# A change to a kernel

A Trainium2 kernel in raw Bass. Each change is traced through the code before it is run; then its result is given, and at the end why.

## The inputs

The reference program's inputs, by name, type and shape:

~~~text
L0_attn_hidden_states: float32 [4, 256, 512]
L0_attn_Wq: float32 [4096, 512]
L0_attn_Wk: float32 [1024, 512]
L0_attn_Wv: float32 [1024, 512]
L0_attn_Wo: float32 [512, 4096]
L0_attn_Wg: float32 [4096, 512]
L0_attn_Win: float32 [32, 512]
L0_attn_dt_bias: float32 [32]
L0_attn_A_log_bias: float32 [32]
L0_attn_gnorm_w: float32 [128]
L0_ffn_router_weight: float32 [64, 512]
L0_ffn_router_bias: float32 [64]
L0_ffn_expert_bias: float32 [64, 512]
L1_attn_in_proj_w: float32 [18560, 512]
L1_attn_conv_w: float32 [10240, 1, 4]
L1_attn_conv_b: float32 [10240]
L1_attn_dt_bias: float32 [128]
L1_attn_A_log: float32 [128]
L1_attn_D: float32 [128]
L1_attn_norm_w: float32 [8192]
L1_attn_out_proj_w: float32 [512, 8192]
L1_ffn_A: float32 [64, 16, 512]
L1_ffn_B: float32 [64, 512, 16]
L1_ffn_Wr: float32 [64, 512]
~~~

## The kernel

This version passes the check below. Parts that the changes do not touch are left out, as marked.

~~~python
from contextlib import ExitStack, contextmanager
import numpy as np
import concourse.bass as bass
from concourse import mybir
F32, F32R, BF16 = mybir.dt.float32, mybir.dt.float32r, mybir.dt.bfloat16
ALU = mybir.AluOpType
ACT = mybir.ActivationFunctionType
AX = mybir.AxisListType
ds = bass.ds
P = 128
NB, SEQ, HID = 4, 256, 512
TOK = NB * SEQ
NT = TOK // P
KC = HID // P
SLAB = 512
HALF = TOK // 2
EPS = 1e-5
HEAD = 32
H0, KV0, D0 = 32, 8, 128
REP0 = H0 // KV0
H1, P1, N1, G1 = 128, 64, 128, 8
INTER = H1 * P1
GH1 = H1 // G1
HH1 = GH1 // 2
NE = 64
RANK = 16
NEG = -3.0e38
GATE_OUT = [("g", 0), ("g", 1), ("g", 2), ("g", 3), ("g", 4), ("o", 0), ("g", 5), ("o", 1),
            ("g", 6), ("o", 2), ("g", 7), ("o", 3), ("o", 4), ("o", 5), ("o", 6), ("o", 7)]
TURN = [4, 6, 8, 10, 11, 12, 13, 14]
YSLOT = [2, 4, 6, 8, 9, 10, 11, 12]
PAIR0 = [0, 1, 2, 3, 4, 5, 6, 7, 8, 9, 10, 10]
SCORE1 = [0, 2, 3, 4, 6, 8, 9, 10]
GRING = 5
def alone(eng):
    eng.nop(nofuse=True)
def before(t):
    if t >= GRING:
        return t - GRING
    return (t + GRING if t + GRING < NT else t) - NT
def bc(ap, shape):
    return ap.unsqueeze(len(shape) - 1).broadcast_to(shape)
@contextmanager
def joined(nc, K):
    with ExitStack() as K.mem:
        K.block = K.mem.enter_context(nc.Block())
        yield
class Core:
    pass
def build(nc, d, out):
    K = Core()
    with ExitStack() as ctx:
        K.sems = []
        def sem(name):
            s = ctx.enter_context(nc.semaphore(name))
            K.sems.append(s)
            return s
        def sb(name, shape, dt=F32):
            return ctx.enter_context(nc.sbuf_tensor(name, shape, dt))
# ... lines 60 to 70 left out
        def bank(name):
            return ctx.enter_context(nc.psum_tensor(name, [P, SLAB], F32))
        K.PJ = [bank("proj0"), bank("proj1")]
        K.PT = bank("turned")
        K.PD = bank("decay")
        K.PY = bank("core_y")
        K.PO = bank("core_o")
# ... lines 78 to 83 left out
        S = {n: sem(n) for n in SEMS}
        K.S = S
        setup_phase(nc, K, d)
        rows = [nc.dram_tensor(f"rows_{n}", s, BF16, kind="Internal").ap() for n, s in
                (("g0", (3, NB, H0, SEQ)), ("n0", (NB, 3 * H0, SEQ)), ("r0", (NB, 3 * H0, SEQ)),
                 ("g1", (3, P, TOK)), ("n1", (3 * P, TOK)))]
        bc_scratch = nc.dram_tensor("bc_scratch", (2 * G1 * N1, TOK), F32, kind="Internal").ap()
        with ExitStack() as mem:
            dt0 = mem.enter_context(nc.sbuf_tensor("dt0", [P, NT, P], F32))
# ... lines 93 to 96 left out
        with ExitStack() as mem:
            dt1 = mem.enter_context(nc.sbuf_tensor("dt1", [P, NT, P], F32))
            from_start = mem.enter_context(nc.sbuf_tensor("from_start", [P, NB, P], F32))
            to_end = mem.enter_context(nc.sbuf_tensor("to_end", [P, NB, P], F32))
            K.CW = mem.enter_context(nc.sbuf_tensor("conv_w", [P, (INTER + 2 * G1 * N1) // P, 4], F32))
            K.CB = mem.enter_context(nc.sbuf_tensor("conv_b", [P, (INTER + 2 * G1 * N1) // P], F32))
# ... lines 103 to 109 left out
        with joined(nc, K):
            gates = K.mem.enter_context(nc.sbuf_tensor("adapter_gates", [P, NT, NE], F32))
            norm_phase(nc, K, "d", d["w_r1"], True)
            router_phase(nc, K, d, 1, gates)
            adapter_phase(nc, K, d, gates, out)
SEMS = (
    ["loaded", "loaded2"]
    + [f"{n}_{v}" for v in "abcd" for n in ("stats", "aggr", "rs", "xn", "xnT", "xh", "xl")]
    + [f"{n}_{v}" for v in "01" for n in ("dt_ld", "dt_a", "dt_v", "dt_T", "dt_c", "dt_st")]
    + [f"{n}_{v}" for v in "01" for n in ("rt_ld", "rt_a", "rt_v", "rt_T", "rt_x")]
    + ["at_ld", "at_set", "at_rows", "at_ra", "at_rope", "at_sum", "at_qh", "at_vT", "at_v", "at_vTT", "at_xc", "at_pair", "at_e", "at_m",
       "at_mask", "at_y", "at_th", "at_gate", "at_yg", "at_sq", "at_ss", "at_p", "at_x", "at_rl"]
    + ["bc_ld", "bc_a", "bc_tap", "bc_th", "bc_p", "bc_cm", "bc_st0", "bc_st1", "bc_st2", "bc_st3"]
    + ["mx_ld", "mx_set", "mx_bc", "mx_row0", "mx_row1", "mx_a", "mx_tap", "mx_th", "mx_cm", "mx_hsT", "mx_pt", "mx_hs", "mx_o",
       "mx_pof", "mx_cb", "mx_bt", "mx_d", "mx_e", "mx_m", "mx_xc", "mx_hd", "mx_xd", "mx_y", "mx_yb", "mx_st",
       "mx_to", "mx_gth", "mx_gate", "mx_q", "mx_rs", "mx_acc0", "mx_acc1", "mx_x", "mx_p", "mx_sum", "mx_rl"]
    + ["ad_gate", "ad_st"]
)
def load_chunk(K, sp, n, c, src, width=SLAB):
    sp.wait_ge(K.lo_done, HEAD + KC * n + c - (KC - 1))
    sp.dma_start(K.RAW[c][:, 0:width], src).then_inc(K.raw_loaded[c], 16)
def split_hi(nc, K, act, n, par, c, last_unit, width=SLAB, scale=1.0):
    act.wait_ge(K.raw_loaded[c], HEAD + 16 * (n + 1))
    if c == 0:
        act.wait_ge(K.unit_done, HEAD + last_unit)
    if not isinstance(scale, float):
        alone(act)
    nc.scalar.activation(K.SH[par][:, c, 0:width], K.RAW[c][:, 0:width], ACT.Copy,
                         scale=scale).then_inc(K.hi_done, 1)
def split_lo(nc, K, dve, n, par, c, width=SLAB, scale=None):
    dve.wait_ge(K.hi_done, HEAD + KC * n + c + 1)
    hi = K.SH[par][:, c, 0:width].bitcast(F32)
    if scale is None:
        op = nc.vector.tensor_tensor(K.SL[par][:, c, 0:width], K.RAW[c][:, 0:width], hi, ALU.subtract)
    else:
        op = nc.vector.scalar_tensor_tensor(K.SL[par][:, c, 0:width], K.RAW[c][:, 0:width], scale, hi,
                                            ALU.mult, ALU.subtract)
    op.then_inc(K.lo_done, 1)
def unit(nc, K, pe, par, parts, wait_slab=None, wait_tile=None):
    if wait_slab is not None:
        pe.wait_ge(K.lo_done, HEAD + KC * (wait_slab + 1))
    if wait_tile is not None:
        pe.wait_ge(K.ot_lo, HEAD + wait_tile + 1)
    to = K.PJ[par] if isinstance(par, int) else par
    for c in range(KC):
        ah, al, bh, bl = parts(c)
        nc.tensor.matmul(to[:, 0:bh.shape[-1]], al, bh, start=(c == 0), stop=False)
        nc.tensor.matmul(to[:, 0:bh.shape[-1]], ah, bl, start=False, stop=False)
        mm = nc.tensor.matmul(to[:, 0:bh.shape[-1]], ah, bh, start=False, stop=(c == KC - 1))
    mm.then_inc(K.unit_done, 1)
def channel_parts(K, slot, block, half):
    def parts(c):
        a, b = slice(block * P, block * P + P), slice(half * HALF, half * HALF + HALF)
        return K.SH[slot][:, c, a], K.SL[slot][:, c, a], K.XTH[:, c, b], K.XTL[:, c, b]
    return parts
def token_parts(K, slot, t):
    def parts(c):
        a = slice(t * P, t * P + P)
        return K.XTH[:, c, a], K.XTL[:, c, a], K.SH[slot][:, c, :], K.SL[slot][:, c, :]
    return parts
def output_parts(K, slot, t):
    def parts(c):
        return K.OTH[t % 2][:, c, :], K.OTL[t % 2][:, c, :], K.SH[slot][:, c, :], K.SL[slot][:, c, :]
    return parts
def turn_tile(nc, K, pe, m, src, free, count):
    pe.wait_ge(K.y_ready, HEAD + m + 1)
    pe.wait_ge(free, HEAD + count)
    for r in range(KC):
        tr = nc.tensor.transpose(K.PT[:, r * P:(r + 1) * P], src[:, r * P:(r + 1) * P], K.ident[:, :])
    tr.then_inc(K.turned, 1)
def tile_hi(nc, K, act, m, t, out_unit):
    act.wait_ge(K.turned, HEAD + m + 1)
    act.wait_ge(K.unit_done, HEAD + out_unit)
    nc.scalar.activation(K.OTH[t % 2][:, :, :].rearrange("p r n -> p (r n)"), K.PT[:, :], ACT.Copy).then_inc(K.ot_hi, 1)
def tile_lo(nc, K, dve, m, t):
    dve.wait_ge(K.ot_hi, HEAD + m + 1)
    return nc.vector.tensor_tensor(K.OTL[t % 2][:, :, :].rearrange("p r n -> p (r n)"), K.PT[:, :],
                                   K.OTH[t % 2][:, :, :].rearrange("p r n -> p (r n)").bitcast(F32),
                                   ALU.subtract).then_inc(K.ot_lo, 1)
def setup_phase(nc, K, d):
    S = K.S
# ... lines 191 to 193 left out
        def _(sp):
            sp.sem_inc(S["loaded"], HEAD)
            sp.sem_inc(S["loaded2"], HEAD)
            for i, sem in enumerate((S["loaded"], S["loaded2"])):
                sp.dma_start(K.X[:, i * NT // 2:(i + 1) * NT // 2, :],
                             d["x"][i * HALF:(i + 1) * HALF, :].rearrange("(t p) n -> p t n", p=P)).then_inc(sem, 16)
            sp.dma_start(K.ident[:, :], d["ident"]).then_inc(S["loaded2"], 16)
            for s in rest[0::4]:
                sp.sem_inc(s, HEAD)
        @block.scalar
        def _(act):
            for s in rest[1::4]:
                act.sem_inc(s, HEAD)
        @block.tensor
        def _(pe):
            for s in rest[2::4]:
                pe.sem_inc(s, HEAD)
        @block.vector
        def _(dve):
            nc.vector.memset(K.mhalf[:, :], -0.5)
            for s in rest[3::4]:
                dve.sem_inc(s, HEAD)
def first_loads(K, sp, n, src, width):
    for c in range(KC):
        load_chunk(K, sp, n, c, src[:, c, :], width)
def first_hi(nc, K, act, n, last_unit, width):
    for c in range(KC):
        split_hi(nc, K, act, n, n % 2, c, last_unit, width=width)
def first_lo(nc, K, dve, n, width):
    for c in range(KC):
        split_lo(nc, K, dve, n, n % 2, c, width=width)
def stream_stats(nc, K, t, sem):
    nc.vector.bn_stats(K.st6[:, t, :], K.X[:, t, :]).then_inc(sem, 1)
def norm_phase(nc, K, v, src, stats_made):
    S = K.S
    stats, aggr, rs, xn, xnT, xh, xl = (S[f"{n}_{v}"] for n in ("stats", "aggr", "rs", "xn", "xnT", "xh", "xl"))
    N, U = K.slab, K.unit
    mem = K.mem
    ve = mem.enter_context(nc.sbuf_tensor(f"var_eps_{v}", [P, NT], F32))
    XN = [mem.enter_context(nc.sbuf_tensor(f"xn{i}_{v}", [P, HID], F32)) for i in range(4)]
# ... lines 234 to 236 left out
    def _(sp):
        first_loads(K, sp, N, src, P)
    @block.vector
    def _(dve):
        def lo(t):
            dve.wait_ge(xh, HEAD + t + 1)
            cols = slice(t * P, (t + 1) * P)
            nc.vector.tensor_tensor(K.XTL[:, :, cols], banks[t % 4][:, :].rearrange("p (c n) -> p c n", c=KC),
                                    K.XTH[:, :, cols].bitcast(F32), ALU.subtract).then_inc(xl, 1)
# ... lines 246 to 267 left out
    def _(pool):
        pool.wait_ge(aggr, HEAD + NT)
        alone(pool)
        nc.gpsimd.tensor_scalar(ve[:, :], K.mv[:, :, 1], EPS, None, ALU.add).then_inc(rs, 1)
        pool.wait_ge(rs, HEAD + 1)
        alone(pool)
        nc.gpsimd.tensor_tensor(K.rstd[:, :], ve[:, :], K.mhalf[:, :], ALU.pow).then_inc(rs, 1)
    @block.tensor
    def _(pe):
        if not stats_made:
            pe.wait_ge(S["loaded2"], HEAD + 32)
        for t in range(NT):
            pe.wait_ge(xn, HEAD + t + 1)
            pe.wait_ge(xl, HEAD + t - 3)
            for c in range(KC):
                tr = nc.tensor.transpose(banks[t % 4][:, c * P:(c + 1) * P], XN[t % 4][:, c * P:(c + 1) * P], K.ident[:, :])
            tr.then_inc(xnT, 1)
    @block.scalar
    def _(act):
        first_hi(nc, K, act, N, U, P)
        for t in range(NT):
            act.wait_ge(xnT, HEAD + t + 1)
            nc.scalar.activation(K.XTH[:, :, t * P:(t + 1) * P],
                                 banks[t % 4][:, :].rearrange("p (c n) -> p c n", c=KC), ACT.Copy).then_inc(xh, 1)
def decay_phase(nc, K, d, layer, rows, dtk, from_start, to_end, first, first_width):
    S = K.S
    ld, av, vv, tt, cc, st = (S[f"{n}_{layer}"] for n in ("dt_ld", "dt_a", "dt_v", "dt_T", "dt_c", "dt_st"))
    WIDE = TOK if layer else SEQ
    N, U = K.slab, K.unit
    mem = K.mem
    def sb(name, shape, dt=F32):
        return mem.enter_context(nc.sbuf_tensor(f"{name}_{layer}", shape, dt))
# ... lines 300 to 305 left out
    Z = 1 + (2 if layer else NB)
    LN = Z + 2
    def part_made(i, k):
        return LN + 1 + kinds * i + k + 1 + (2 if layer and i else 0)
    G_READY, R_READY = 10, 11
# ... lines 311 to 351 left out
    def _(act):
        first_hi(nc, K, act, N + 1, U, first_width)
        act.wait_ge(ld, HEAD + 32)
        nc.scalar.activation(ea[:, :], alog[:, :], ACT.Exp).then_inc(av, 1)
        for b in range(2 if layer else NB):
            half = b if layer else b // 2
# ... lines 358 to 365 left out
        act.wait_ge(vv, HEAD + 1)
        nc.scalar.activation(e[:, :], dd[:, :], ACT.Exp).then_inc(av, 1)
        act.wait_ge(vv, HEAD + 2)
        nc.scalar.activation(dd[:, :], w[:, :], ACT.Ln).then_inc(av, 1)
        act.wait_ge(av, HEAD + LN)
        nc.scalar.activation(R[:, :], dd[:, :], ACT.Exp, scale=-1.0).then_inc(av, 1)
        def out_of_psum(use, dst):
            for i in range(2):
                act.wait_ge(tt, HEAD + 2 * use + i + 1)
                src = K.PT[:, :].rearrange("p (t h) -> p t h", t=4)
                if layer == 0:
                    nc.scalar.activation(dst[:, i::2, 0:H0], K.PT[:, 0:P].rearrange("p (b h) -> p b h", b=NB),
                                         ACT.Copy).then_inc(cc, 1)
                elif dst is dtk:
                    nc.scalar.activation(dst[:, 4 * i:4 * i + 4, :], src, ACT.Copy).then_inc(cc, 1)
                else:
                    chunk = 1 if dst is from_start else 0
                    nc.scalar.activation(dst[:, 2 * i:2 * i + 2, :], src[:, chunk::2, :], ACT.Copy).then_inc(cc, 1)
        out_of_psum(0, dtk)
        for i in range(3):
# ... lines 386 to 388 left out
            if layer and i == 0:
                nc.scalar.activation(e[:, :], G[:, :], ACT.Exp).then_inc(av, 1)
                act.wait_ge(vv, HEAD + R_READY)
                nc.scalar.activation(w[:, :], R[:, :], ACT.Exp, scale=-1.0).then_inc(av, 1)
            elif layer:
                out_of_psum(i, from_start if i == 1 else to_end)
# ... lines 395 to 402 left out
        def step(op):
            nonlocal n
            n += 1
            op.then_inc(vv, 1)
            dve.wait_ge(vv, HEAD + n)
# ... lines 408 to 439 left out
def attention_phase(nc, K, d, rows, dtk):
    S = K.S
    N, U, T = K.slab, K.unit, K.tile
    SLOTS, OFF = 28, 12
# ... lines 444 to 452 left out
    PAIRS = len(pairs)
    with ExitStack() as mem:
        def sb(name, shape, dt=F32):
            return mem.enter_context(nc.sbuf_tensor(f"at_{name}", shape, dt))
        PS = [K.PO, mem.enter_context(nc.psum_tensor("at_scores", [P, SLAB], F32))]
        PD = [K.PD, mem.enter_context(nc.psum_tensor("at_decay", [P, SLAB], F32))]
        QH, QL = (sb(n, [P, REP0, TOK], F32R) for n in ("q_hi", "q_lo"))
        KH, KL = (sb(n, [P, TOK], F32R) for n in ("k_hi", "k_lo"))
# ... lines 461 to 464 left out
        XC = [sb(f"xc{i}", [P, REP0, D0]) for i in range(4)]
        EX = [sb(f"ex{i}", [P, REP0, P]) for i in range(2)]
        M = [sb(f"m{i}", [P, REP0, P]) for i in range(4)]
        GT = [sb(f"gate{i}", [P, SLAB]) for i in range(GRING)]
        SQ = [sb(f"sq{i}", [P, SLAB]) for i in range(2)]
# ... lines 470 to 474 left out
        RHS = sb("g_rows", [15, NB, REP0, SEQ], BF16)
        LHS = sb("j_rows", [15, 2, TOK], BF16)
# ... lines 477 to 479 left out
        def rotation(s):
            return s if s < 2 else s - 2
        def rotated(s, k, q):
            kind, i = units[s]
            return k[:, i * HALF:(i + 1) * HALF] if kind == "k" else q[:, i % 4, (i // 4) * HALF:(i // 4 + 1) * HALF]
        def load_slab(sp, n, kind, g, c):
            if kind == 0:
                load_chunk(K, sp, n, c, d["w_kv"][ds(g, 1), :, c, :].rearrange("g p n -> (g p) n"), 256)
            else:
                w = d[{1: "w_q", 2: "w_g", 3: "w_o"}[kind]]
                load_chunk(K, sp, n, c, w[ds(g, 1), :, c, :].rearrange("g p n -> (g p) n"))
# ... lines 491 to 590 left out
        def hi(act, n, g, j, c):
            u = U if (j == 0) else U + SLOTS * g + ended[j]
            split_hi(nc, K, act, n + j, (N + j) % 2, c, u, width=256 if j in (0, 4) else SLAB,
                     scale=gnorm[:, :] if j == 3 else 1.0)
        def lo(dve, n, j, c):
            split_lo(nc, K, dve, n + j, (N + j) % 2, c, width=256 if j in (0, 4) else SLAB,
                     scale=gnorm[:, :] if j == 3 else None)
        @block.scalar
        def _(act):
            act.wait_ge(S["at_set"], HEAD + 1)
            def round_(g, last):
                n, u, m = N + 4 * g, U + SLOTS * g, T + NT * g
                for s, (kind, i) in enumerate(units):
# ... lines 604 to 621 left out
                    for k in range(PAIRS):
                        if PAIR0[k] == r:
# ... lines 624 to 626 left out
                            if pairs[k][1] == 1:
                                nc.scalar.activation(ex, PD[k % 2][:, :], ACT.Exp).then_inc(S["at_e"], 1)
                            else:
                                nc.scalar.activation(ex, PD[k % 2][:, :], ACT.Relu, scale=-1.0).then_inc(S["at_rl"], 1)
                                act.wait_ge(S["at_rl"], HEAD + 8 * g + 2 * pairs[k][0] + (pairs[k][1] == 2) + 1)
                                nc.scalar.activation(ex, ex, ACT.Exp, scale=-1.0).then_inc(S["at_e"], 1)
                    if kind == "v":
                        act.wait_ge(K.unit_done, HEAD + u + s + 1)
                        act.wait_ge(S["at_vTT"], HEAD + 2 * g)
                        nc.scalar.activation(vT[:, i * HALF:(i + 1) * HALF], K.PJ[s % 2][:, :], ACT.Copy).then_inc(S["at_vT"], 1)
                    elif kind == "g":
                        act.wait_ge(K.unit_done, HEAD + u + s + 1)
                        act.wait_ge(K.turned, HEAD + m + before(i) + 1)
                        nc.scalar.activation(GT[i % GRING][:, :], K.PJ[s % 2][:, :], ACT.Tanh, scale=0.5).then_inc(S["at_th"], 1)
                    if 1 <= s < 13 and units[s - 1][0] in "kq":
                        q = rotation(s - 1)
# ... lines 643 to 648 left out
        def _(dve):
# ... lines 650 to 654 left out
            def round_(g, last):
                n, u, m = N + 4 * g, U + SLOTS * g, T + NT * g
                for s, (kind, i) in enumerate(units):
# ... lines 658 to 673 left out
                    for k in range(PAIRS):
                        if PAIR0[k] == r:
# ... lines 676 to 678 left out
                            nc.vector.tensor_tensor(M[k % 4][:, :, :].rearrange("p h n -> p (h n)"), PS[k % 2][:, :],
                                                    EX[k % 2][:, :, :].rearrange("p h n -> p (h n)"), ALU.mult).then_inc(S["at_m"], 1)
                    if kind == "k" or kind == "q":
                        q = rotation(s)
# ... lines 683 to 686 left out
                        A, B = (x.rearrange("p (b n) -> p b n", b=2) for x in (ropeA[q % 3][:, :], ropeB[q % 2][:, :]))
# ... lines 688 to 706 left out
        def _(pool):
            def round_(g):
                m = T + NT * g
                for s, (kind, i) in enumerate(units):
# ... lines 711 to 731 left out
                    for t in range(NT):
                        if YSLOT[t] - 2 == r:
                            pool.wait_ge(S["at_v"], HEAD + 2 * g + t // 4 + 1)
                            pool.wait_ge(S["at_y"], HEAD + (NT * g + (t - 2 if t % 2 == 0 else t - 3)))
                            alone(pool)
                            nc.gpsimd.tensor_tensor(XC[t % 4][:, :, :], V[:, t:t + 1, :].broadcast_to([P, REP0, D0]),
                                                    bc(dtk[:, t, ds(REP0 * g, REP0)], [P, REP0, D0]), ALU.mult).then_inc(S["at_xc"], 1)
                    if kind == "k" or kind == "q":
# ... lines 740 to 754 left out
def router_phase(nc, K, d, layer, gates):
    S = K.S
    ld, av, vv, tt, xs = (S[f"{n}_{layer}"] for n in ("rt_ld", "rt_a", "rt_v", "rt_T", "rt_x"))
    N, U = K.slab, K.unit
    mem = K.mem
    def sb(name, shape, dt=F32):
        return mem.enter_context(nc.sbuf_tensor(f"rt{layer}_{name}", shape, dt))
    bias = sb("bias", [P, 1])
    EB = sb("expert_bias", [P, HID])
# ... lines 764 to 769 left out
    banks = [K.PT, K.PO]
    banks4 = [K.PJ[0], K.PJ[1], K.PY, K.PD]
    block = K.block
    @block.sync
    def _(sp):
        if layer:
            first_loads(K, sp, N + 1, d["w_ab"][0], SLAB)
        if layer == 0:
            sp.dma_start(bias[:, :], d["router_bias"]).then_inc(ld, 16)
            for i in range(2):
                sp.dma_start(EB[i * NE:(i + 1) * NE, :], d["expert_bias"]).then_inc(ld, 16)
# ... lines 781 to 804 left out
    def _(act):
# ... lines 806 to 818 left out
        act.wait_ge(vv, HEAD + 2)
        nc.scalar.activation(E[:, :, :], LG[:, :, :], ACT.Exp).then_inc(av, 1)
        if layer == 0:
            act.wait_ge(tt, HEAD + 3)
            nc.scalar.activation(wT[:, :], K.PT[:, :], ACT.Copy).then_inc(av, 1)
            act.wait_ge(vv, HEAD + 13)
            for t in range(NT):
                nc.scalar.activation(K.X[:, t, :], K.X[:, t, :], ACT.Identity, bias=shift[:, t:t + 1],
                                     scale=gain[:, t:t + 1]).then_inc(av, 1)
    @block.vector
    def _(dve):
# ... lines 830 to 832 left out
        def step(op):
            nonlocal n
            n += 1
            op.then_inc(vv, 1)
            dve.wait_ge(vv, HEAD + n)
# ... lines 838 to 847 left out
        step(op)
        step(nc.vector.tensor_tensor(LG[:, :, :], LG[:, :, :], top[:, :, 0:1].broadcast_to([P, NT, NE]),
                                     ALU.subtract))
        if layer == 0:
# ... lines 852 to 890 left out
def conv_start(nc, act, acc, bankp, cw3, cb, inc):
    nc.scalar.activation(acc[:, :], bankp[:, :], ACT.Identity, bias=cb, scale=cw3).then_inc(inc, 1)
def conv_taps(nc, dve, acc, bankp, taps, tap, count):
    a = acc[:, :].rearrange("p (b n) -> p b n", b=2)
    x = bankp[:, :].rearrange("p (b n) -> p b n", b=2)
    for k in range(1, 4):
        if k > 1:
            dve.wait_ge(tap, HEAD + count + k - 1)
        nc.vector.scalar_tensor_tensor(a[:, :, k:], x[:, :, 0:SEQ - k], taps[3 - k], a[:, :, k:],
                                       ALU.mult, ALU.add).then_inc(tap, 1)
def bc_phase(nc, K, d, scratch):
    S = K.S
    N, U = K.slab, K.unit
    mem = K.mem
    acc = [mem.enter_context(nc.sbuf_tensor(f"bc_acc{i}", [P, HALF], F32)) for i in range(4)]
    th = [mem.enter_context(nc.sbuf_tensor(f"bc_th{i}", [P, HALF], F32)) for i in range(2)]
# ... lines 907 to 911 left out
        def load(k):
            for c in range(KC):
                load_chunk(K, sp, N + k, c, d["w_bc"][k, :, c, :])
# ... lines 915 to 926 left out
    def _(pe):
        with pe.Fori(0, 2) as i:
            for j in range(2):
                for u in range(8):
                    pe.wait_ge(S["bc_tap"], HEAD + 3 * (16 * i + 8 * j + u - 3))
                    unit(nc, K, pe, banks[u % 4], channel_parts(K, (N + j) % 2, u % 4, u // 4), wait_slab=N + 2 * i + j)
# ... lines 933 to 968 left out
    def _(pool):
        with pool.Fori(0, 2) as i:
            for u in range(0, 16, 2):
                n = 16 * i + u
                pool.wait_ge(S["bc_th"], HEAD + n + 1)
                pool.wait_ge(S["bc_cm"], HEAD + n)
                alone(pool)
                a, w = acc[u % 4][:, :], th[u % 2][:, :]
                nc.gpsimd.tensor_tensor(w, w, a, ALU.mult).then_inc(S["bc_p"], 1)
                pool.wait_ge(S["bc_p"], HEAD + 8 * i + u // 2 + 1)
                alone(pool)
                nc.gpsimd.tensor_tensor(a, w, a, ALU.add).then_inc(S["bc_cm"], 1)
    K.slab += 4
    K.unit += 32
def mixer_phase(nc, K, d, rows, scratch, dtk, from_start, to_end):
    S = K.S
    N, U, T = K.slab, K.unit, K.tile
    SLOTS, OFF = 24, 8
# ... lines 987 to 993 left out
    HW = HH1 * P1
    POOL_SILU = 6
    gain = 1.0 / (INTER // G1)
    with ExitStack() as mem:
        def sb(name, shape, dt=F32):
            return mem.enter_context(nc.sbuf_tensor(f"mx_{name}", shape, dt))
        PD = [K.PD, mem.enter_context(nc.psum_tensor("mx_decay1", [P, SLAB], F32))]
        XB = [K.PJ[0], PD[1], K.PJ[1], K.PY, PD[1], K.PJ[0], K.PJ[1], K.PY]
        HS = sb("HS", [P, NT, HW])
        ACC = sb("ACC", [P, NT, HID])
        BT, CT = sb("BT", [P, TOK]), sb("CT", [P, TOK])
        CBM = sb("CBM", [P, NT, P])
        BK = sb("BK", [P, NB, N1])
        acc = [sb(f"acc{i}", [P, HALF]) for i in range(3)]
        th = sb("th", [P, HALF])
        EX = [sb(f"ex{i}", [P, 4, P]) for i in range(2)]
        M = [sb(f"m{i}", [P, 4, P]) for i in range(4)]
        XCH = [sb(f"xch{i}", [P, HH1, P1]) for i in range(2)]
        XD, TO, ST = sb("xd", [P, HH1, P1]), sb("to", [P, HW]), sb("st", [P, HW])
        HD = [sb(f"hd{i}", [P, HW]) for i in range(2)]
        acc.append(HD[1])
        TH = [th, TO]
        GT = [sb(f"gate{i}", [P, SLAB]) for i in range(GRING)]
        K.OTH = [sb(f"oth{i}", [P, KC, P], F32R) for i in range(2)]
        K.OTL = [sb(f"otl{i}", [P, KC, P], F32R) for i in range(2)]
        RHS = [sb(f"g_rows{i}", [15, HH1, SEQ], BF16) for i in range(2)]
        LHS = [sb(f"j_rows{i}", [15, 2, SEQ], BF16) for i in range(2)]
        tri = sb("tri", [P, P])
        DB, NW = sb("DB", [P, H1]), sb("NW", [P, INTER // P])
# ... lines 1023 to 1025 left out
        def whole(ap):
            return ap.rearrange("g p n -> (g p) n")
        @block.sync
        def _(sp):
            def slab(q, j):
                w = d[("w_x", "w_gate", "w_out")[j % 3]]
                for c in range(KC):
                    load_chunk(K, sp, N + 3 * q + j, c, whole(w[ds(q + (j == 3), 1), :, c, :]))
            def row_loads(q, b):
                i = b % 2
                sp.wait_ge(S["mx_d"], HEAD + 16 * q + 4 * b - 4)
                sp.dma_start(RHS[i][0:3, :, :], G3[:, ds(HH1 * q, HH1), b * SEQ:(b + 1) * SEQ]).then_inc(S[f"mx_row{i}"], 16)
                for k in range(2):
                    sp.dma_start(LHS[i][3:15, k, :], N3[ds(3 * HH1 * q + 12 * k, 12), b * SEQ:(b + 1) * SEQ]).then_inc(S[f"mx_row{i}"], 16)
# ... lines 1040 to 1064 left out
        def _(pe):
            def product(q, s, t):
                b = t // 2
                pe.wait_ge(S["mx_m"], HEAD + 16 * q + 2 * t + 2)
                pe.wait_ge(S["mx_xc"], HEAD + NT * q + t + 1)
                pe.wait_ge(S["mx_yb"], HEAD + NT * q + t)
# ... lines 1071 to 1076 left out
                if t % 2 == 0:
                    pe.wait_ge(S["mx_xd"], HEAD + NB * q + b + 1)
                    pe.wait_ge(S["mx_to"], HEAD + NB * q + b)
                    nc.tensor.matmul(K.PO[:, :], BK[:, b, :], XD[:, :, :], start=True, stop=True).then_inc(S["mx_o"], 1)
                else:
                    pe.wait_ge(S["mx_st"], HEAD + NB * q + b + 1)
                    nc.tensor.matmul(K.PO[:, :], CT[:, t * P:(t + 1) * P], ST[:, :], start=True, stop=True).then_inc(S["mx_pof"], 1)
            def half(g, s):
                q = 2 * g + s
                n, m = N + 3 * q, T + NT * q
                for sl, (kind, i) in enumerate(units):
# ... lines 1088 to 1101 left out
                    if s == 0 and sl in (4, 6):
                        i4 = (sl - 4) // 2
                        pe.wait_ge(S["mx_bc"], HEAD + 32 * (g + 1))
                        if i4 == 0:
                            pe.wait_ge(S["mx_to"], HEAD + NB * q)
                        pe.wait_ge(S["mx_cb"], HEAD + 2 * g + i4)
                        for k in range(4):
# ... lines 1109 to 1114 left out
                            tr = nc.tensor.transpose(K.PO[:, b * P:(b + 1) * P], BT[:, 2 * b * P:(2 * b + 1) * P], K.ident[:, :])
                        tr.then_inc(S["mx_a"], 1)
                    if r in YSLOT:
                        t = YSLOT.index(r)
                        if s == 0 and t == 0:
                            pe.wait_ge(S["mx_bt"], HEAD + g + 1)
                        product(q, s, t)
                    if r in SCORE1:
                        t = SCORE1.index(r)
                        b = t // 2
                        pe.wait_ge(S[f"mx_row{b % 2}"], HEAD + 96 * q + 48 * (b // 2 + 1))
                        for k in range(2):
                            pe.wait_ge(S["mx_e"], HEAD + 16 * q + 2 * t + k - 1)
                            if t == 0 and k == 1:
                                pe.wait_ge(S["mx_tap"], HEAD + 3 * (NT * q + 5))
                            cols = slice((t % 2) * P, (t % 2 + 1) * P)
                            nc.tensor.matmul(PD[k][:, :], LHS[b % 2][:, k, cols], RHS[b % 2][:, 4 * k:4 * k + 4, cols],
                                             start=True, stop=True).then_inc(S["mx_d"], 1)
                    pk, pi = units[sl - 2]
                    if sl in (0, 2):
                        pe.wait_ge(S["mx_acc1" if s == 0 else "mx_acc0"], HEAD + (NT * g + (7 if sl == 0 else 8) - (NT if s == 0 else 0)))
                    elif sl == 1:
                        pe.wait_ge(S["mx_e"], HEAD + 16 * q)
                    elif sl == 3:
                        pe.wait_ge(S["mx_yb"], HEAD + NT * q)
                    elif sl < 10:
                        pe.wait_ge(S["mx_tap"], HEAD + 3 * (NT * q + (1, 0, 2, 3, 5, 6)[sl - 4] + 1))
                    elif pk == "g":
                        pe.wait_ge(S["mx_gate"], HEAD + NT * q + pi + 1)
                    else:
                        pe.wait_ge(S["mx_acc0" if s == 0 else "mx_acc1"], HEAD + NT * g + pi + 1)
                    slot, w = (N + s + slab_of[kind]) % 2, n + slab_of[kind]
                    if kind == "x":
                        unit(nc, K, pe, XB[i], channel_parts(K, slot, i % 4, i // 4), wait_slab=w)
                    elif kind == "g":
# ... lines 1150 to 1155 left out
        def channel_scale(q, j, c):
            return NW[:, ds(4 * q + c, 1)] if j == 2 else None
        @block.scalar
        def _(act):
            act.wait_ge(S["mx_set"], HEAD + 1)
            def half(g, s, last):
                q = 2 * g + s
                n, u0, m = N + 3 * q, U + SLOTS * q, T + NT * q
                for sl, (kind, i) in enumerate(units):
                    r = sl - OFF
                    for j, c in split.get(sl, []):
                        if last and s == 1 and j == 3:
                            continue
                        w = channel_scale(q, j, c)
                        split_hi(nc, K, act, n + j, (N + s + j) % 2, c, u0 + ended[j], scale=1.0 if w is None else w)
                    if r in TURN:
                        t = TURN.index(r)
                        prev = u0 + out_slot[t - 2] + 1 if t >= 2 else u0 - SLOTS + out_slot[t + 6] + 1
                        tile_hi(nc, K, act, m + t, t, prev)
                        if s == 0 and t == 0:
                            act.wait_ge(S["mx_rs"], HEAD + 3 * NT * g)
                        act.wait_ge(S["mx_q"], HEAD + NT * q + t)
                        act.wait_ge(S["mx_cm"], HEAD + NT * (q + 1))
                        nc.scalar.activation(TH[0][:, :], GT[t % GRING][:, :], ACT.Square,
                                             accum_out=SSQ[:, s, t:t + 1]).then_inc(S["mx_q"], 1)
                    if 4 <= sl < 12:
                        u = sl - 4
# ... lines 1183 to 1185 left out
                                             K.PT[:, :].rearrange("p (t n) -> p t n", t=4), ACT.Copy).then_inc(S["mx_hs"], 1)
                    if s == 0 and sl == 8:
                        act.wait_ge(S["mx_a"], HEAD + 3 * g + 3)
                        nc.scalar.activation(BK[:, :, :].rearrange("p b n -> p (b n)"), K.PO[:, :], ACT.Copy).then_inc(S["mx_bt"], 1)
                    if r in YSLOT and YSLOT.index(r) % 2 == 0:
                        b = YSLOT.index(r) // 2
                        act.wait_ge(S["mx_o"], HEAD + NB * q + b + 1)
                        nc.scalar.activation(ST[:, :], K.PO[:, :], ACT.Copy).then_inc(S["mx_st"], 1)
                    if r in SCORE1:
                        t = SCORE1.index(r)
                        for k in range(2):
                            act.wait_ge(S["mx_d"], HEAD + 16 * q + 2 * t + k + 1)
                            act.wait_ge(S["mx_m"], HEAD + 16 * q + 2 * t + k - 1)
                            ex = EX[k][:, :, :].rearrange("p h n -> p (h n)")
                            nc.scalar.activation(ex, PD[k][:, :], ACT.Relu, scale=-1.0).then_inc(S["mx_rl"], 1)
                            act.wait_ge(S["mx_rl"], HEAD + 16 * q + 2 * t + k + 1)
                            nc.scalar.activation(ex, ex, ACT.Exp, scale=-1.0).then_inc(S["mx_e"], 1)
                    if kind == "x":
                        act.wait_ge(K.unit_done, HEAD + u0 + sl + 1)
                        act.wait_ge(S["mx_hsT"], HEAD + NT * q + max(sl - 3, 0))
                        if i == 3:
                            act.wait_ge(K.y_ready, HEAD + m)
                        blk = 4 * q + i % 4
                        alone(act)
                        conv_start(nc, act, acc[sl % 4], XB[i], K.CW[:, ds(blk, 1), 3], K.CB[:, ds(blk, 1)], S["mx_p"])
                    elif kind == "g":
                        act.wait_ge(K.unit_done, HEAD + u0 + sl + 1)
                        act.wait_ge(K.turned, HEAD + m + before(i) + 1)
                        nc.scalar.activation(GT[i % GRING][:, :], K.PJ[sl % 2][:, :], ACT.Tanh, scale=0.5).then_inc(S["mx_gth"], 1)
                    elif s == 0:
                        act.wait_ge(K.unit_done, HEAD + u0 + sl + 1)
                        act.wait_ge(S["mx_x"], HEAD + NT * g)
                        nc.scalar.activation(ACC[:, i, :], K.PJ[sl % 2][:, :], ACT.Copy).then_inc(S["mx_acc0"], 1)
                    if 1 <= sl < 9:
                        act.wait_ge(S["mx_tap"], HEAD + 3 * (NT * q + sl))
                        act.wait_ge(S["mx_cm"], HEAD + NT * q + sl - 2)
                        if sl == 1:
                            act.wait_ge(S["mx_q"], HEAD + NT * q)
                        if sl == 2:
                            act.wait_ge(S["mx_sum"], HEAD + NB * q)
                        nc.scalar.activation(TH[(sl - 1) % 2][:, :], acc[(sl - 1) % 4][:, :], ACT.Tanh).then_inc(S["mx_th"], 1)
            with act.Fori(0, G1 - 1) as g:
# ... lines 1228 to 1232 left out
        def _(dve):
# ... lines 1234 to 1238 left out
            def half(g, s, last):
                q = 2 * g + s
                n, u0, m = N + 3 * q, U + SLOTS * q, T + NT * q
                for sl, (kind, i) in enumerate(units):
                    r = sl - OFF
                    for j, c in split.get(sl, []):
                        if last and s == 1 and j == 3:
                            continue
                        split_lo(nc, K, dve, n + j, (N + s + j) % 2, c, scale=channel_scale(q, j, c))
                    if r in TURN:
                        tile_lo(nc, K, dve, m + TURN.index(r), TURN.index(r))
                    if s == 0 and sl in (4, 6):
                        i4 = (sl - 4) // 2
                        dve.wait_ge(S["mx_a"], HEAD + 3 * g + i4 + 1)
                        nc.vector.tensor_tensor(CBM[:, 4 * i4:4 * i4 + 4, :], K.PO[:, :].rearrange("p (t n) -> p t n", t=4),
                                                tri[:, :].unsqueeze(1).broadcast_to([P, 4, P]), ALU.mult).then_inc(S["mx_cb"], 1)
                    if r in YSLOT:
                        t = YSLOT.index(r)
# ... lines 1257 to 1260 left out
                        if t % 2:
                            dve.wait_ge(S["mx_pof"], HEAD + NB * q + b + 1)
                            dve.wait_ge(K.y_ready, HEAD + m + t - 2 + 1)
                            if t == 1:
                                dve.wait_ge(S["mx_cm"], HEAD + NT * (q + 1))
                            nc.vector.tensor_tensor(TO[:, :].rearrange("p (h n) -> p h n", h=HH1), K.PO[:, :].rearrange("p (h n) -> p h n", h=HH1),
                                                    bc(from_start[:, b, ds(HH1 * q, HH1)], [P, HH1, P1]), ALU.mult).then_inc(S["mx_to"], 1)
                    if r in SCORE1:
                        t = SCORE1.index(r)
                        for k in range(2):
                            dve.wait_ge(S["mx_e"], HEAD + 16 * q + 2 * t + k + 1)
                            dve.wait_ge(S["mx_y"], HEAD + NT * q + t - 1)
                            nc.vector.tensor_tensor(M[(2 * t + k) % 4][:, :, :], EX[k][:, :, :],
                                                    CBM[:, t:t + 1, :].broadcast_to([P, 4, P]), ALU.mult).then_inc(S["mx_m"], 1)
                    if kind == "x":
                        dve.wait_ge(S["mx_p"], HEAD + NT * q + i + 1)
                        blk = 4 * q + i % 4
                        conv_taps(nc, dve, acc[sl % 4], XB[i], [K.CW[:, ds(blk, 1), k] for k in range(3)], S["mx_tap"], 3 * (NT * q + i))
                    if 1 + POOL_SILU <= sl < 9:
                        dve.wait_ge(S["mx_th"], HEAD + NT * q + sl)
                        dve.wait_ge(S["mx_cm"], HEAD + NT * q + sl - 1)
                        a = acc[(sl - 1) % 4][:, :]
                        nc.vector.scalar_tensor_tensor(a, TH[(sl - 1) % 2][:, :], 1.0, a, ALU.add, ALU.mult).then_inc(S["mx_cm"], 1)
                    if kind == "g":
                        dve.wait_ge(S["mx_gth"], HEAD + NT * q + i + 1)
                        nc.vector.scalar_tensor_tensor(GT[i % GRING][:, :], GT[i % GRING][:, :], 1.0, K.PJ[sl % 2][:, :],
                                                       ALU.add, ALU.mult).then_inc(S["mx_gate"], 1)
                    elif kind == "o" and s == 1:
                        dve.wait_ge(K.unit_done, HEAD + u0 + sl + 1)
                        dve.wait_ge(S["mx_acc0"], HEAD + NT * g + i + 1)
                        nc.vector.tensor_tensor(ACC[:, i, :], K.PJ[sl % 2][:, :], ACC[:, i, :], ALU.add).then_inc(S["mx_acc1"], 1)
                        dve.wait_ge(S["mx_acc1"], HEAD + NT * g + i + 1)
                        dve.wait_ge(S["mx_rs"], HEAD + 3 * (NT * g + i + 1))
                        nc.vector.scalar_tensor_tensor(K.X[:, i, :], ACC[:, i, :], R1[:, i:i + 1], K.X[:, i, :],
                                                       ALU.mult, ALU.add).then_inc(S["mx_x"], 1)
                        if last:
                            dve.wait_ge(S["mx_x"], HEAD + NT * g + i + 1)
                            stream_stats(nc, K, i, S["stats_d"])
            with dve.Fori(0, G1 - 1) as g:
# ... lines 1300 to 1304 left out
        def _(pool):
            pool.wait_ge(S["mx_ld"], HEAD + 64)
            def half(g, s):
# ... lines 1308 to 1310 left out
                for sl in range(SLOTS):
# ... lines 1312 to 1321 left out
                    if r in YSLOT:
# ... lines 1323 to 1325 left out
                        if t % 2:
                            pool.wait_ge(S["mx_to"], HEAD + NB * q + b + 1)
                            alone(pool)
                            nc.gpsimd.tensor_tensor(HD[t % 2][:, :], HD[t % 2][:, :], TO[:, :], ALU.add).then_inc(S["mx_sum"], 1)
                            pool.wait_ge(S["mx_sum"], HEAD + NB * q + b + 1)
                        pool.wait_ge(S["mx_gate"], HEAD + NT * q + t + 1)
                        alone(pool)
                        nc.gpsimd.tensor_tensor(GT[t % GRING][:, :], GT[t % GRING][:, :], HD[t % 2][:, :], ALU.mult).then_inc(K.y_ready, 1)
                    if s == 1 and r in TURN:
                        t = TURN.index(r)
                        pool.wait_ge(S["mx_q"], HEAD + NT * q + t + 1)
                        alone(pool)
                        nc.gpsimd.tensor_tensor(ms[:, t:t + 1], SSQ[:, 0, t:t + 1], SSQ[:, 1, t:t + 1], ALU.add).then_inc(S["mx_rs"], 1)
                        pool.wait_ge(S["mx_rs"], HEAD + 3 * (NT * g + t) + 1)
                        alone(pool)
                        nc.gpsimd.tensor_scalar(ms[:, t:t + 1], ms[:, t:t + 1], gain, 4 * EPS, ALU.mult, ALU.add).then_inc(S["mx_rs"], 1)
                        pool.wait_ge(S["mx_rs"], HEAD + 3 * (NT * g + t) + 2)
                        pool.wait_ge(S["mx_x"], HEAD + NT * g)
                        alone(pool)
                        nc.gpsimd.tensor_tensor(R1[:, t:t + 1], ms[:, t:t + 1], K.mhalf[:, 0:1], ALU.pow).then_inc(S["mx_rs"], 1)
                    if r in SCORE1:
                        t = SCORE1.index(r)
# ... lines 1348 to 1371 left out
def adapter_phase(nc, K, d, gates, out):
    S = K.S
    N, U, T = K.slab, K.unit, K.tile
    SLOTS = 16
# ... lines 1376 to 1380 left out
    def sb(name, shape, dt=F32):
        return mem.enter_context(nc.sbuf_tensor(f"ad_{name}", shape, dt))
    GT = [sb(f"gate{i}", [P, SLAB]) for i in range(GRING)]
# ... lines 1384 to 1388 left out
    def _(sp):
        for j in range(1, 4):
            for c in range(KC):
                load_chunk(K, sp, N + j, c, d["w_ab"][j, :, c, :])
        for t in range(NT):
            sp.wait_ge(S["ad_gate"], HEAD + NT + t + 1)
            sp.dma_start(out[t * P:(t + 1) * P, :], K.X[:, t, :]).then_inc(S["ad_st"], 16)
        sp.wait_ge(S["ad_st"], HEAD + 16 * NT)
# ... lines 1397 to 1415 left out
    def _(act):
        for h in range(2):
            n, u0, m = N + 2 * h, U + SLOTS * h, T + NT * h
            for s, (kind, i) in enumerate(GATE_OUT):
                if s in split and not (h == 1 and split[s][0] == 2):
                    j, c = split[s]
                    split_hi(nc, K, act, n + j, (N + j) % 2, c, u0 + ended[j])
                if s in TURN:
                    t = TURN.index(s)
                    prev = u0 + out_slot[t - 2] + 1 if t >= 2 else u0 - SLOTS + out_slot[t + 6] + 1
                    tile_hi(nc, K, act, m + t, t, prev if h or t >= 2 else U)
# ... lines 1427 to 1447 left out
def slabs(w):
    n, rows = w.shape[0] // SLAB, SLAB
    return w.reshape(n, rows, KC, P).transpose(0, 3, 2, 1)
def narrow(w):
    return w.reshape(w.shape[0], KC, P).transpose(2, 1, 0)
def output_slabs(w):
    return w.T.reshape(w.shape[1] // SLAB, KC, P, HID).transpose(0, 2, 1, 3)
def layout(a):
# ... lines 1456 to 1466 left out
    return {
# ... lines 1468 to 1475 left out
        "w_dt0": np.tile(narrow(a["L0_attn_Win"]), (1, 1, P // H0)), "dt_bias0": np.tile(a["L0_attn_dt_bias"], P // H0).reshape(-1, 1),
        "a_log0": np.tile(a["L0_attn_A_log_bias"], P // H0).reshape(-1, 1), "gnorm": a["L0_attn_gnorm_w"].reshape(-1, 1),
        "w_r0": np.tile(narrow(a["L0_ffn_router_weight"]), (1, 1, P // NE)), "router_bias": np.tile(a["L0_ffn_router_bias"], P // NE).reshape(-1, 1),
# ... lines 1479 to 1483 left out
        "conv_b": a["L1_attn_conv_b"].reshape(conv_dim // P, P).T,
        "D": np.broadcast_to(a["L1_attn_D"], (P, H1)), "norm_w": a["L1_attn_norm_w"].reshape(INTER // P, P).T,
        "w_r1": np.tile(narrow(a["L1_ffn_Wr"]), (1, 1, P // NE)),
        "w_ab": _adapters(a["L1_ffn_A"], a["L1_ffn_B"]),
    }
def _adapters(A, B):
    sa = slabs(A.reshape(NE * RANK, HID))
    sb = B.transpose(0, 2, 1).reshape(2, KC, P, HID).transpose(0, 2, 1, 3)
    return np.stack([sa[0], sb[0], sa[1], sb[1]])
def kernel(**inputs):
    import concourse.bacc as bacc
    from concourse.bass_utils import run_bass_kernel_spmd
    arrays = {f"in_{k}": np.ascontiguousarray(v) for k, v in layout({k: np.asarray(v) for k, v in inputs.items()}).items()}
    nc = bacc.Bacc("TRN2", target_bir_lowering=False, num_devices=1)
    d = {k[3:]: nc.dram_tensor(k, v.shape, mybir.dt.from_np(v.dtype), kind="ExternalInput").ap() for k, v in arrays.items()}
    out = nc.dram_tensor("out_0", (TOK, HID), F32, kind="ExternalOutput").ap()
    build(nc, d, out)
    r = run_bass_kernel_spmd(nc, [arrays], core_ids=[0])
    return r.results[0]["out_0"].reshape(NB, SEQ, HID)
~~~

## The check

Each version is built for the chip and then run in the instruction-level simulator with its race detector on. The run must end, and the outputs must be finite and agree with the reference within bounds. A version can fail by a data race, a semaphore race, a deadlock, NaN or inf, wrong values, a read of memory that it has not written, or a refusal by the build. The simulator fills memory that was never written with NaN and refuses most reads of bytes that still belong to an earlier tile.

## Change 1, to the kernel above

~~~diff
--- before.py
+++ after.py
@@ -1006,7 +1006,6 @@
         BK = sb("BK", [P, NB, N1])
         acc = [sb(f"acc{i}", [P, HALF]) for i in range(3)]
         th = sb("th", [P, HALF])
-        EX = [sb(f"ex{i}", [P, 4, P]) for i in range(2)]
         M = [sb(f"m{i}", [P, 4, P]) for i in range(4)]
         XCH = [sb(f"xch{i}", [P, HH1, P1]) for i in range(2)]
         XD, TO, ST = sb("xd", [P, HH1, P1]), sb("to", [P, HW]), sb("st", [P, HW])
@@ -1124,7 +1123,7 @@
                         b = t // 2
                         pe.wait_ge(S[f"mx_row{b % 2}"], HEAD + 96 * q + 48 * (b // 2 + 1))
                         for k in range(2):
-                            pe.wait_ge(S["mx_e"], HEAD + 16 * q + 2 * t + k - 1)
+                            pe.wait_ge(S["mx_m"], HEAD + 16 * q + 2 * t + k - 1)
                             if t == 0 and k == 1:
                                 pe.wait_ge(S["mx_tap"], HEAD + 3 * (NT * q + 5))
                             cols = slice((t % 2) * P, (t % 2 + 1) * P)
@@ -1134,7 +1133,7 @@
                     if sl in (0, 2):
                         pe.wait_ge(S["mx_acc1" if s == 0 else "mx_acc0"], HEAD + (NT * g + (7 if sl == 0 else 8) - (NT if s == 0 else 0)))
                     elif sl == 1:
-                        pe.wait_ge(S["mx_e"], HEAD + 16 * q)
+                        pe.wait_ge(S["mx_m"], HEAD + 16 * q)
                     elif sl == 3:
                         pe.wait_ge(S["mx_yb"], HEAD + NT * q)
                     elif sl < 10:
@@ -1195,11 +1194,9 @@
                         t = SCORE1.index(r)
                         for k in range(2):
                             act.wait_ge(S["mx_d"], HEAD + 16 * q + 2 * t + k + 1)
-                            act.wait_ge(S["mx_m"], HEAD + 16 * q + 2 * t + k - 1)
-                            ex = EX[k][:, :, :].rearrange("p h n -> p (h n)")
-                            nc.scalar.activation(ex, PD[k][:, :], ACT.Relu, scale=-1.0).then_inc(S["mx_rl"], 1)
+                            nc.scalar.activation(PD[k][:, :], PD[k][:, :], ACT.Relu, scale=-1.0).then_inc(S["mx_rl"], 1)
                             act.wait_ge(S["mx_rl"], HEAD + 16 * q + 2 * t + k + 1)
-                            nc.scalar.activation(ex, ex, ACT.Exp, scale=-1.0).then_inc(S["mx_e"], 1)
+                            nc.scalar.activation(PD[k][:, :], PD[k][:, :], ACT.Exp, scale=-1.0).then_inc(S["mx_e"], 1)
                     if kind == "x":
                         act.wait_ge(K.unit_done, HEAD + u0 + sl + 1)
                         act.wait_ge(S["mx_hsT"], HEAD + NT * q + max(sl - 3, 0))
@@ -1270,7 +1267,7 @@
                         for k in range(2):
                             dve.wait_ge(S["mx_e"], HEAD + 16 * q + 2 * t + k + 1)
                             dve.wait_ge(S["mx_y"], HEAD + NT * q + t - 1)
-                            nc.vector.tensor_tensor(M[(2 * t + k) % 4][:, :, :], EX[k][:, :, :],
+                            nc.vector.tensor_tensor(M[(2 * t + k) % 4][:, :, :], PD[k][:, :].rearrange("p (h n) -> p h n", h=4),
                                                     CBM[:, t:t + 1, :].broadcast_to([P, 4, P]), ALU.mult).then_inc(S["mx_m"], 1)
                     if kind == "x":
                         dve.wait_ge(S["mx_p"], HEAD + NT * q + i + 1)
~~~

### Trace

1. The diff, hunk by hunk.
 - Hunk 1 drops the two SBUF tiles `EX`, [128, 4, 128] fp32 each.
 - Hunk 2: the score matmul into `PD[k]` waits on `mx_m` instead of `mx_e`, with the same count 16q+2t+k-1.
 - Hunk 3: the PE unit at `sl == 1` waits on `mx_m` 16q instead of `mx_e` 16q.
 - Hunk 4: ScalarE runs Relu and Exp in place in `PD[k]` and loses its `mx_m` wait.
 - Hunk 5: the DVE product reads `PD[k]`, viewed as [128, 4, 128], in place of `EX[k]`.

2. Hunk 1. Every printed use of the mixer's `EX` is in hunks 4 and 5, and both are rewritten. The attention phase has its own `EX`. Parts of `mixer_phase` are left out, so an unprinted use cannot be examined. SBUF use falls by 4 KiB per partition, so space is no concern.

3. Hunk 2: does the matmul overwrite a bank still in use? `PD[k]` at index n = 2t+k was last used at n-2. DVE increments `mx_m` once per product in order, so 16q+2t+k-1 means indices up to 2t+k-2 are complete.
 - q=0, t=0, k=0: HEAD-1, met at once, and no mixer score precedes it. k=1: HEAD+0, likewise.
 - t=1, k=0: HEAD+1, so index 0 is read out of `PD[0]`. k=1: HEAD+2, so index 1 is read out of `PD[1]`.
 - t=7, k=1: HEAD+14, so index 13 is done.
 - q=1, t=0, k=0: HEAD+15, so index 14 of the previous half, its last `PD[0]` use, is done.
 The last reader is now DVE, and `mx_m` is DVE's own completion. Each `mx_m` also follows its `mx_e`, so the new wait covers the old one.

4. Hunk 3: `XB` names `PD[1]` for i=1 and i=4. At `sl == 1` the unit writes `PD[1]` with `mx_m >= 16q`, which covers index 16q-1, the last DVE read of `PD[1]` in the previous half. At sl=4 the branch `sl < 10` takes tuple entry 0, value 1, giving 3*(8q+2): the three taps of unit 1 are done, and the first tap follows `conv_start` through `mx_p`. Before the score with t=0, k=1, the kept wait `mx_tap` 3*(8q+5) covers the taps of i=4. No convolution data in `PD[1]` is alive when ScalarE starts rewriting that bank.

5. Hunk 4: who writes the bytes Relu reads? The wait `mx_d` 16q+2t+k+1 covers exactly the matmul of index 2t+k. That matmul writes 4*128 = 512 columns, the full bank, with `start=True`, so no byte is unwritten. Relu writes the same 512 columns, Exp waits on `mx_rl` at 16q+2t+k+1, which is this Relu, and then rewrites them. Read-after-write on one engine is therefore closed by a semaphore rather than by queue order.

6. Is the removed `mx_m` wait needed on ScalarE? It kept `EX[k]` from being overwritten before DVE had read index n-2. Now the overwritten memory is `PD[k]`. Order to Relu of index n: DVE read of n-2, `mx_m`, PE wait, matmul n, `mx_d`, ScalarE wait. That chain has the same count, so the direct wait is not needed for the bank. Other ScalarE writes in the printed code carry their own waits, for example: `ACC` has `mx_x`, `TH` has `mx_cm` and, in its slots, `mx_q` or `mx_sum`, `GT` has `turned`, and `acc` has `mx_hsT` and, for i=3, `y_ready`. The wait lines before the `mx_hs` copy are left out and give no finding.

7. PSUM collisions. The Trainium skill's page "PSUM — Partial Sum Buffer" says two engines must not be in one bank and quadrant at once, reads against reads included. For one index the users are PE, then ScalarE (after `mx_d`), then DVE (after `mx_e` 16q+2t+k+1, meaning this Exp has completed), then PE again (after `mx_m`). Each handover is a completion. While DVE reads `PD[0]`, ScalarE may work in `PD[1]`, which is a separate bank tile. No overlap is left.

8. Operand rules. ScalarE writes fp32 to PSUM, which that page allows, and at `scale=-1.0` the value chain is the former one in fp32. The DVE product has one PSUM input, `PD[k]`; `CBM` and `M` are SBUF, so the limit of one PSUM tensor input holds. The view "p (h n) -> p h n" with h=4 matches `M` and the broadcast `CBM`. ScalarE and DVE writes do not change the has_written bits; every later matmul group on the bank begins with `start=True`, both the scores and `unit` at c=0, so stale ScalarE data is not accumulated onto.

9. Could the later PE wait close a cycle? Score t at `SCORE1[t]` now needs DVE's products of t-1, made at `SCORE1[t-1]`, an earlier slot.
 - t=1 at r=2 needs the products of r=0; product 0 at r=2 comes just before it on PE and already asks for `mx_m` 2.
 - t=3 at r=4 needs t=2's products from r=3. DVE there waits `mx_y` 8q+1, product 0, issued by PE at r=2.
 - t=6 at r=9 needs t=5's products from r=8. DVE waits `mx_y` 8q+4, products 0 to 3, and product 3 is issued at r=8 ahead of the score. Its `tile_lo` for t=2 and the `mx_pof` of t=3 also come from r=8.
 - t=7 at r=10 needs t=6's products from r=9, with `mx_y` 8q+5; product 4 is at r=9.
 Each needed PE instruction stands earlier in PE's stream than the waiting score. The wait at `sl == 1` asks for products ended at r=10 of the previous half, before PE's new half. For q=0 it is HEAD+0. No printed cycle appears; unprinted waits in `half` remain unexamined.

10. Semaphores. After the setup's `HEAD`, `mx_m` is incremented only by the DVE product in the printed code, 16 per half, always growing. `mx_e` keeps its ScalarE increments and the DVE waiter. The PE counts 16q+... use the same step, so no wait can be met by a foreign increment.

11. Weighing. The riskiest new access is DVE's direct read of `PD[k]` against the next matmul into that bank; `pe.wait_ge(S["mx_m"], HEAD + 16 * q + 2 * t + k - 1)` closes it, and `mx_m` 16q closes the convolution's reuse of `PD[1]`. The removed ScalarE wait is replaced through `mx_d`. The expected result is a pass, with the small remaining risk in unprinted uses of `EX` or of the bank.

Verdict before the run: it passes the check (chance of passing: 91 in 100).

### Result

The version passed the check. It also gave the right result on a Trainium2 chip.

## Why change 1 passed

A near version produced NaN or inf:

~~~text
NonfiniteError: dt.float32@decay_set:[[512, 128], [1, 512]]_acted has 26240 nonfinite elements, 40.0390625%
~~~

From that version to this one:

~~~diff
--- before.py
+++ after.py
@@ -123,5 +123,5 @@
     + ["mx_ld", "mx_set", "mx_bc", "mx_row0", "mx_row1", "mx_a", "mx_tap", "mx_th", "mx_cm", "mx_hsT", "mx_pt", "mx_hs", "mx_o",
        "mx_pof", "mx_cb", "mx_bt", "mx_d", "mx_e", "mx_m", "mx_xc", "mx_hd", "mx_xd", "mx_y", "mx_yb", "mx_st",
-       "mx_to", "mx_gth", "mx_gate", "mx_q", "mx_rs", "mx_acc0", "mx_acc1", "mx_x", "mx_p", "mx_sum"]
+       "mx_to", "mx_gth", "mx_gate", "mx_q", "mx_rs", "mx_acc0", "mx_acc1", "mx_x", "mx_p", "mx_sum", "mx_rl"]
     + ["ad_gate", "ad_st"]
 )
@@ -1195,5 +1195,7 @@
                         for k in range(2):
                             act.wait_ge(S["mx_d"], HEAD + 16 * q + 2 * t + k + 1)
-                            nc.scalar.activation(PD[k][:, :], PD[k][:, :], ACT.Exp).then_inc(S["mx_e"], 1)
+                            nc.scalar.activation(PD[k][:, :], PD[k][:, :], ACT.Relu, scale=-1.0).then_inc(S["mx_rl"], 1)
+                            act.wait_ge(S["mx_rl"], HEAD + 16 * q + 2 * t + k + 1)
+                            nc.scalar.activation(PD[k][:, :], PD[k][:, :], ACT.Exp, scale=-1.0).then_inc(S["mx_e"], 1)
                     if kind == "x":
                         act.wait_ge(K.unit_done, HEAD + u0 + sl + 1)
@@ -1266,6 +1268,6 @@
                             dve.wait_ge(S["mx_e"], HEAD + 16 * q + 2 * t + k + 1)
                             dve.wait_ge(S["mx_y"], HEAD + NT * q + t - 1)
-                            nc.vector.scalar_tensor_tensor(M[(2 * t + k) % 4][:, :, :], PD[k][:, :].rearrange("p (h n) -> p h n", h=4), 1.0,
-                                                           CBM[:, t:t + 1, :].broadcast_to([P, 4, P]), ALU.min, ALU.mult).then_inc(S["mx_m"], 1)
+                            nc.vector.tensor_tensor(M[(2 * t + k) % 4][:, :, :], PD[k][:, :].rearrange("p (h n) -> p h n", h=4),
+                                                    CBM[:, t:t + 1, :].broadcast_to([P, 4, P]), ALU.mult).then_inc(S["mx_m"], 1)
                     if kind == "x":
                         dve.wait_ge(S["mx_p"], HEAD + NT * q + i + 1)
~~~

The easiest place to break is the bank itself, since `PD[k]` now serves as the score output, the exponential's work space and the DVE operand. The score matmul's wait on `mx_m` at `HEAD + 16 * q + 2 * t + k - 1` means the DVE has finished index 2t+k-2 before PE rewrites that bank. `mx_d` then hands it to ScalarE and `mx_e` to DVE, so the deleted ScalarE wait is covered through PE. The wait `mx_m` 16q at `sl == 1` does the same for the convolution's use of `PD[1]`. The rule against two engines in one bank and quadrant comes from the PSUM skill page.

The near version breaks in the values. It applied `ACT.Exp` straight to `PD[k]` and clamped afterwards with `ALU.min` on DVE. The message reports 26240 nonfinite elements in an `_acted` result, 40.0390625% of 128 × 512, so the check stops at the exponential's own output; the later min comes too late. The name `decay_set` makes `PD[0]`, the bank "decay", likely. The entries are likely overflow from positive exponents. Here `ACT.Relu` with `scale=-1.0`, then `ACT.Exp` with `scale=-1.0`, gives exp(min(x, 0)), at most 1, and `mx_rl` orders the pair. The near version on a chip: not run.

The trace in hindsight. The forecast was right. Steps 3, 6 and 7 decided it: the moved `mx_m` count covers index 2t+k-2, and the removed ScalarE wait is carried through PE and `mx_d`. Step 8 touched the value risk only in "the value chain is the former one in fp32"; it did not say that the Relu keeps the exponent at or below zero, which is what the near version lacked. Steps 2 and 9 rest partly on left-out lines: other uses of `EX`, the `mx_y` increments, other waits in `half`. The pass settles that the build found no missing `EX` and that the simulator run met no deadlock and no data race, and the chip run gave the right result. No step of it fails.

To carry over. When an exponential is moved in place into PSUM, check that the next matmul waits for the bank's new last reader, and that any clamp stands before the exponential, because a min after it leaves the overflow in its own output.
